# Mamba phase: new slot tables for the TensorE tiles, the output projection and the residual adds

A Trainium2 kernel in raw Bass, reviewed for correctness before it was run.

## The reference

~~~python
import numpy as np
import jax
import jax.numpy as jnp
def _softmax(x, axis=-1):
    return jax.nn.softmax(x, axis=axis)
def _gelu(x):
    return jax.nn.gelu(x, approximate=True)
def _silu(x):
    return jax.nn.silu(x)
def _sigmoid(x):
    return jax.nn.sigmoid(x)
def _layernorm(x, axis=-1, eps=1e-05):
    m = jnp.mean(x, axis=axis, keepdims=True)
    v = jnp.var(x, axis=axis, keepdims=True)
    return (x - m) / jnp.sqrt(v + eps)
def _scatter_add(tgt, idx, src, axis=0):
    return tgt.at[idx].add(src)
def _segment_sum(src, seg, n):
    return jax.ops.segment_sum(src, seg, n)
kernel_name = 'mk_perceiver_d1_seqx_r4_7b4057'
def setup_inputs(seed: int=0):
    np.random.seed(seed)
    _w = jnp.asarray
    def _rec_inputs():
        import jax
        import jax.numpy as jnp
        _rk = jax.random.key(seed)
        x = -0.0003929 + 0.9999 * jax.random.normal(jax.random.fold_in(_rk, 1), (32, 64, 512), jnp.float32)
        _lenS = 64 - jax.random.randint(jax.random.fold_in(_rk, 7), (32,), 0, max(1, 64 // 4) + 1, jnp.int32)
        _lenS2 = 256 - jax.random.randint(jax.random.fold_in(_rk, 8), (32,), 0, max(1, 256 // 4) + 1, jnp.int32)
        _ctx_2048P = jax.random.normal(jax.random.fold_in(_rk, 11), (32, 16, 512), jnp.float32)
        _ctx_2048c = jax.random.dirichlet(jax.random.fold_in(_rk, 511), 0.3 * jnp.ones((16,), jnp.float32), (32, 256))
        _ctx_2048t = jnp.einsum('bsk,bkd->bsd', _ctx_2048c, _ctx_2048P)
        _ctx_2048t = _ctx_2048t * jax.lax.rsqrt(jnp.mean(jnp.square(_ctx_2048t)) + 1e-12) * 0.953939
        ctx_2048 = -0.000514642 + 1.00011 * (_ctx_2048t + 0.3 * jax.random.normal(jax.random.fold_in(_rk, 611), (32, 256, 512), jnp.float32))
        return (x, ctx_2048)
    x, ctx_2048 = _rec_inputs()
    def _L0_xattn_setup():
        import jax, jax.numpy as jnp
        import numpy as np
        NUM_HEADS = 16
        def _qdq(x):
            s = jnp.maximum(jnp.max(jnp.abs(x), axis=-1, keepdims=True) / 127.0, 1e-08)
            return jnp.clip(jnp.round(x / s), -127.0, 127.0) * s
        key = jax.random.key(seed)
        ks = jax.random.split(key, 8)
        B, N, M, D = (2, 1024, 128, 512)
        w_std = 0.02
        return {'x': jax.random.normal(ks[0], (B, N, D), jnp.float32), 'cond': jax.random.normal(ks[1], (B, M, D), jnp.float32), 'wq': jax.random.normal(ks[2], (D, D), jnp.float32) * w_std, 'bq': jax.random.normal(ks[3], (D,), jnp.float32) * w_std, 'wkv': jax.random.normal(ks[4], (2 * D, D), jnp.float32) * w_std, 'bkv': jax.random.normal(ks[5], (2 * D,), jnp.float32) * w_std, 'wp': jax.random.normal(ks[6], (D, D), jnp.float32) * w_std, 'bp': jax.random.normal(ks[7], (D,), jnp.float32) * w_std}
    _L0_xattn_all = _L0_xattn_setup()
    _L0_xattn_in = {k: v for k, v in _L0_xattn_all.items() if k in ('wq', 'bq', 'wkv', 'bkv', 'wp', 'bp')}
    del _L0_xattn_all
    def _L0_attn_setup():
        import jax, jax.numpy as jnp
        import numpy as np
        D_MODEL = 512
        STATE = 16
        KCONV = 4
        EXPAND = 2
        D_INNER = D_MODEL * EXPAND
        EPS = 1e-05
        def _silu(v):
            return v * jax.nn.sigmoid(v)
        key = jax.random.key(seed)
        ks = jax.random.split(key, 10)
        s = 0.02
        x = jax.random.normal(ks[0], (2, 512, D_MODEL), dtype=jnp.float32)
        norm_w = jnp.ones((D_MODEL,), jnp.float32)
        in_proj_w = jax.random.normal(ks[1], (D_INNER * 2, D_MODEL), jnp.float32) * s
        conv_w = jax.random.normal(ks[2], (D_INNER, 1, KCONV), jnp.float32) * s
        conv_b = jnp.zeros((D_INNER,), jnp.float32)
        x_proj_w = jax.random.normal(ks[3], (STATE * 2 + 1, D_INNER), jnp.float32) * s
        dt_w = jax.random.normal(ks[4], (D_INNER, 1), jnp.float32) * s
        dt_b = jnp.zeros((D_INNER,), jnp.float32)
        A_log = jnp.log(jnp.broadcast_to(jnp.arange(1, STATE + 1, dtype=jnp.float32)[None, :], (D_INNER, STATE)))
        D_param = jnp.ones((D_INNER,), jnp.float32)
        out_proj_w = jax.random.normal(ks[5], (D_MODEL, D_INNER), jnp.float32) * s
        return {'x': x, 'norm_w': norm_w, 'in_proj_w': in_proj_w, 'conv_w': conv_w, 'conv_b': conv_b, 'x_proj_w': x_proj_w, 'dt_w': dt_w, 'dt_b': dt_b, 'A_log': A_log, 'D_param': D_param, 'out_proj_w': out_proj_w}
    _L0_attn_all = _L0_attn_setup()
    _L0_attn_in = {k: v for k, v in _L0_attn_all.items() if k in ('norm_w', 'in_proj_w', 'conv_w', 'conv_b', 'x_proj_w', 'dt_w', 'dt_b', 'A_log', 'D_param', 'out_proj_w')}
    del _L0_attn_all
    def _L0_ffn_setup():
        import jax, jax.numpy as jnp
        import numpy as np
        EPS = 1e-08
        def _rmsnorm(x, g):
            return g * (x * jax.lax.rsqrt(jnp.mean(x * x, axis=-1, keepdims=True) + EPS))
        def _act_quant(x):
            scale = 127.0 / jnp.clip(jnp.max(jnp.abs(x), axis=-1, keepdims=True), 0.0001, None)
            y = jnp.clip(jnp.round(x * scale), -128, 127) / scale
            return x + jax.lax.stop_gradient(y - x)
        def _ternary_quant(w):
            s = jnp.mean(jnp.abs(w))
            wq = jnp.round(jnp.tanh(w / (s + EPS))) * jnp.arctanh(s)
            return w + jax.lax.stop_gradient(wq - w)
        def _linear_bit(x, w, g):
            xq = _act_quant(_rmsnorm(x, g))
            wq = _ternary_quant(w)
            return jnp.einsum('bsd,od->bso', xq, wq)
        key = jax.random.key(seed)
        k = jax.random.split(key, 4)
        B, S, D, H = (4, 512, 512, 2048)
        std_up = float(np.sqrt(2.0 / (D + H)))
        std_dn = float(np.sqrt(2.0 / (H + D)))
        return {'x': jax.random.normal(k[0], (B, S, D), dtype=jnp.float32), 'w1': jax.random.normal(k[1], (H, D), dtype=jnp.float32) * std_up, 'g1': jnp.ones((D,), dtype=jnp.float32), 'w2': jax.random.normal(k[2], (H, D), dtype=jnp.float32) * std_up, 'g2': jnp.ones((D,), dtype=jnp.float32), 'w3': jax.random.normal(k[3], (D, H), dtype=jnp.float32) * std_dn, 'g3': jnp.ones((H,), dtype=jnp.float32)}
    _L0_ffn_all = _L0_ffn_setup()
    _L0_ffn_in = {k: v for k, v in _L0_ffn_all.items() if k in ('w1', 'g1', 'w2', 'g2', 'w3', 'g3')}
    del _L0_ffn_all
    return {'x': x, 'ctx_2048': ctx_2048, 'L0_xattn_wq': _L0_xattn_in['wq'], 'L0_xattn_bq': _L0_xattn_in['bq'], 'L0_xattn_wkv': _L0_xattn_in['wkv'], 'L0_xattn_bkv': _L0_xattn_in['bkv'], 'L0_xattn_wp': _L0_xattn_in['wp'], 'L0_xattn_bp': _L0_xattn_in['bp'], 'L0_attn_norm_w': _L0_attn_in['norm_w'], 'L0_attn_in_proj_w': _L0_attn_in['in_proj_w'], 'L0_attn_conv_w': _L0_attn_in['conv_w'], 'L0_attn_conv_b': _L0_attn_in['conv_b'], 'L0_attn_x_proj_w': _L0_attn_in['x_proj_w'], 'L0_attn_dt_w': _L0_attn_in['dt_w'], 'L0_attn_dt_b': _L0_attn_in['dt_b'], 'L0_attn_A_log': _L0_attn_in['A_log'], 'L0_attn_D_param': _L0_attn_in['D_param'], 'L0_attn_out_proj_w': _L0_attn_in['out_proj_w'], 'L0_ffn_w1': _L0_ffn_in['w1'], 'L0_ffn_g1': _L0_ffn_in['g1'], 'L0_ffn_w2': _L0_ffn_in['w2'], 'L0_ffn_g2': _L0_ffn_in['g2'], 'L0_ffn_w3': _L0_ffn_in['w3'], 'L0_ffn_g3': _L0_ffn_in['g3']}
def reference(x, ctx_2048, L0_xattn_wq, L0_xattn_bq, L0_xattn_wkv, L0_xattn_bkv, L0_xattn_wp, L0_xattn_bp, L0_attn_norm_w, L0_attn_in_proj_w, L0_attn_conv_w, L0_attn_conv_b, L0_attn_x_proj_w, L0_attn_dt_w, L0_attn_dt_b, L0_attn_A_log, L0_attn_D_param, L0_attn_out_proj_w, L0_ffn_w1, L0_ffn_g1, L0_ffn_w2, L0_ffn_g2, L0_ffn_w3, L0_ffn_g3):
    import jax
    import jax.numpy as jnp
    def _L0_xattn_ref(x, cond, wq, bq, wkv, bkv, wp, bp):
        import jax, jax.numpy as jnp
        import numpy as np
        NUM_HEADS = 16
        def _qdq(x):
            s = jnp.maximum(jnp.max(jnp.abs(x), axis=-1, keepdims=True) / 127.0, 1e-08)
            return jnp.clip(jnp.round(x / s), -127.0, 127.0) * s
        B, N, C = x.shape
        M = cond.shape[1]
        H = NUM_HEADS
        Dh = C // H
        q = _qdq(x) @ _qdq(wq).T + bq
        kv = cond @ wkv.T + bkv
        k, v = jnp.split(kv, 2, axis=-1)
        q = q.reshape(B, N, H, Dh)
        k = k.reshape(B, M, H, Dh)
        v = v.reshape(B, M, H, Dh)
        scale = 1.0 / np.sqrt(Dh)
        attn = jax.nn.softmax(jnp.einsum('bnhd,bmhd->bhnm', q, k) * scale, axis=-1)
        o = jnp.einsum('bhnm,bmhd->bnhd', attn, v).reshape(B, N, C)
        out = _qdq(o) @ _qdq(wp).T + bp
        return out
    def _L0_attn_ref(x, norm_w, in_proj_w, conv_w, conv_b, x_proj_w, dt_w, dt_b, A_log, D_param, out_proj_w):
        import jax, jax.numpy as jnp
        import numpy as np
        D_MODEL = 512
        STATE = 16
        KCONV = 4
        EXPAND = 2
        D_INNER = D_MODEL * EXPAND
        EPS = 1e-05
        def _silu(v):
            return v * jax.nn.sigmoid(v)
        residual = x
        xn = x * jax.lax.rsqrt(jnp.mean(x * x, axis=-1, keepdims=True) + EPS) * norm_w
        xz = jnp.einsum('bld,ed->ble', xn, in_proj_w)
        x_inner, z = jnp.split(xz, 2, axis=-1)
        xc = jnp.transpose(x_inner, (0, 2, 1))
        xc = jax.lax.conv_general_dilated(xc, conv_w, window_strides=(1,), padding=[(KCONV - 1, 0)], dimension_numbers=('NCH', 'OIH', 'NCH'), feature_group_count=D_INNER)
        xc = xc + conv_b[None, :, None]
        xc = _silu(jnp.transpose(xc, (0, 2, 1)))
        x_ssm = jnp.einsum('bld,ed->ble', xc, x_proj_w)
        dt = jax.nn.softplus(x_ssm[..., -1:] * dt_w[:, 0] + dt_b)
        B_p = x_ssm[..., :STATE]
        C_p = x_ssm[..., STATE:2 * STATE]
        A = -jnp.exp(A_log)
        batch = x.shape[0]
        h0 = jnp.zeros((batch, D_INNER, STATE), x.dtype)
        def step(h, inp):
            dt_t, B_t, C_t, u_t = inp
            dA = jnp.exp(dt_t[..., None] * A)
            h = dA * h + (dt_t * u_t)[..., None] * B_t[:, None, :]
            y_t = jnp.sum(h * C_t[:, None, :], axis=-1) + D_param * u_t
            return (h, y_t)
        seq_first = lambda a: jnp.swapaxes(a, 0, 1)
        _, ys = jax.lax.scan(step, h0, (seq_first(dt), seq_first(B_p), seq_first(C_p), seq_first(xc)))
        y = jnp.swapaxes(ys, 0, 1)
        y = y * _silu(z)
        return jnp.einsum('ble,de->bld', y, out_proj_w) + residual
    def _L0_ffn_ref(x, w1, g1, w2, g2, w3, g3):
        import jax, jax.numpy as jnp
        import numpy as np
        EPS = 1e-08
        def _rmsnorm(x, g):
            return g * (x * jax.lax.rsqrt(jnp.mean(x * x, axis=-1, keepdims=True) + EPS))
        def _act_quant(x):
            scale = 127.0 / jnp.clip(jnp.max(jnp.abs(x), axis=-1, keepdims=True), 0.0001, None)
            y = jnp.clip(jnp.round(x * scale), -128, 127) / scale
            return x + jax.lax.stop_gradient(y - x)
        def _ternary_quant(w):
            s = jnp.mean(jnp.abs(w))
            wq = jnp.round(jnp.tanh(w / (s + EPS))) * jnp.arctanh(s)
            return w + jax.lax.stop_gradient(wq - w)
        def _linear_bit(x, w, g):
            xq = _act_quant(_rmsnorm(x, g))
            wq = _ternary_quant(w)
            return jnp.einsum('bsd,od->bso', xq, wq)
        swish = jax.nn.silu(_linear_bit(x, w1, g1))
        x_v = _linear_bit(x, w2, g2)
        h = swish * x_v
        return _linear_bit(h, w3, g3)
    x = x + _L0_xattn_ref(_layernorm(x, axis=-1), ctx_2048, L0_xattn_wq, L0_xattn_bq, L0_xattn_wkv, L0_xattn_bkv, L0_xattn_wp, L0_xattn_bp)
    x = x + _L0_attn_ref(_layernorm(x, axis=-1), L0_attn_norm_w, L0_attn_in_proj_w, L0_attn_conv_w, L0_attn_conv_b, L0_attn_x_proj_w, L0_attn_dt_w, L0_attn_dt_b, L0_attn_A_log, L0_attn_D_param, L0_attn_out_proj_w)
    x = x + _L0_ffn_ref(_layernorm(x, axis=-1), L0_ffn_w1, L0_ffn_g1, L0_ffn_w2, L0_ffn_g2, L0_ffn_w3, L0_ffn_g3)
    return x
_drawn_inputs = setup_inputs
def setup_inputs(seed=0):
    import zlib
    import numpy as np
    out = dict(_drawn_inputs(seed))
    spreads = {'L0_attn_norm_w': (1.0, 0.6),
     'L0_attn_conv_b': (0.0, 0.494),
     'L0_attn_dt_b': (0.0, 0.8),
     'L0_attn_D_param': (1.0, 0.6),
     'L0_ffn_g1': (1.0, 0.6),
     'L0_ffn_g2': (1.0, 0.6),
     'L0_ffn_g3': (1.0, 0.6)}
    factors = {'L0_xattn_wq': 3.858,
     'L0_xattn_bq': 62.36,
     'L0_xattn_bkv': 3.455,
     'L0_attn_in_proj_w': 4.527,
     'L0_attn_conv_w': 7.063,
     'L0_attn_x_proj_w': 8.0,
     'L0_attn_dt_w': 8.0,
     'L0_attn_A_log': 8.0,
     'L0_attn_out_proj_w': 4.356,
     'L0_ffn_w1': 8.0,
     'L0_ffn_w2': 8.0,
     'L0_ffn_w3': 8.0}
    for name, (base, spread) in spreads.items():
        noise = np.random.default_rng([zlib.crc32(name.encode()), seed]).standard_normal(out[name].shape)
        drawn = base * np.exp(spread * noise) if base else spread * noise
        out[name] = jnp.asarray(drawn.astype(out[name].dtype))
    for name, factor in factors.items():
        out[name] = (out[name] * factor).astype(out[name].dtype)
    return out
~~~

## The kernel before

This version passed the check below.

Parts that the change does not touch are left out, as marked.

~~~python
from contextlib import ExitStack
import concourse.bass as bass
from concourse import mybir
F32 = mybir.dt.float32
BF16 = mybir.dt.bfloat16
F32R = mybir.dt.float32r
ALU = mybir.AluOpType
ACT = mybir.ActivationFunctionType
AX = mybir.AxisListType
P = 128
D = 512
B, L, LC = 32, 64, 256
NT = B * L
H, DH = 16, 32
DI = 1024
NS = 16
KC = 4
F = 2048
DC = D // P
U = NT // P
BU = P // L
CU = BU * LC
BLK = BU * DC
ROUND = 1.5 * 2.0 ** 23
class Chain:
# ... lines 26 to 31 left out
    def enter(self, i, per):
        self.before, self.per = self.base + self.n, per
        self.base, self.n = self.before + i * per, 0
    def leave(self, turns):
        assert self.n == self.per, (self.n, self.per)
        self.base, self.n = self.before + turns * self.per, 0
def next_place(nc):
    return -(-nc.sbuf_base // 32) * 32
def constants(nc, ctx):
    c = {}
    c["ident"] = ctx.enter_context(nc.sbuf_tensor("ident", [P, P], F32))
    c["identb"] = ctx.enter_context(nc.sbuf_tensor("identb", [P, P], BF16))
    c["ones"] = ctx.enter_context(nc.sbuf_tensor("ones", [P, P], F32))
    c["mhalf"] = ctx.enter_context(nc.sbuf_tensor("mhalf", [P, 32], F32))
    c["rounder"] = ctx.enter_context(nc.sbuf_tensor("rounder", [P, 2], F32))
    zeroed = ctx.enter_context(nc.semaphore("zeroed"))
    made = ctx.enter_context(nc.semaphore("made"))
# ... lines 49 to 64 left out
def xattn(nc, io, c, xres, statsout, w):
    with ExitStack() as ctx:
        def sb(name, shape, dt=F32):
            return ctx.enter_context(nc.sbuf_tensor(name, shape, dt))
        def sem(name):
            return ctx.enter_context(nc.semaphore(name))
        def at(name, shape, offset):
            return nc.alloc_sbuf_tensor_at(name, shape, F32, offset=offset)[:]
        WKV_BYTES = DC * 2 * D * 4
# ... lines 74 to 113 left out
        psK = ctx.enter_context(nc.psum_tensor("psK", [P, 2, 512], F32))
        psS = ctx.enter_context(nc.psum_tensor("psS", [P, 2, 512], F32))
        psT = ctx.enter_context(nc.psum_tensor("psT", [P, 512], F32))
        psO = ctx.enter_context(nc.psum_tensor("psO", [P, 2, 512], F32))
        psM = ctx.enter_context(nc.psum_tensor("psM", [P, 512], F32))
# ... lines 119 to 138 left out
        SETUP_TURNS = 2 * DC + 1
        AHEAD = 2
# ... lines 141 to 210 left out
        def _(dve):
# ... lines 212 to 297 left out
            def normalise(u):
                dve.wait_ge(on_made, 2 * u + 2)
                link(dve.tensor_tensor(on[:], on[:], bvB[:], ALU.add))
                quantise(on, omax, so, iso, oint).then_inc(oint_made, 1)
            def residual(u):
                dve.wait_ge(out_done, u + 1)
                dve.scalar_tensor_tensor(proj[:], psM[:], so[:, 0:1], swpB[:], ALU.mult, ALU.mult).then_inc(out_read, 1)
# ... lines 305 to 309 left out
                dve.bn_stats(statsout[:, bass.ds(u, 1), :].rearrange("p a d -> p (a d)"), xu)
            def unit(u, before=True, after=True):
                for i in range(BLK):
                    if i < BLK - 1:
# ... lines 314 to 316 left out
                    if i == 0 and after:
                        prepare(u + 1)
                    if i == 0 and before:
                        evacuate(u - 1, 1)
                    if i == 1 and before:
                        normalise(u - 1)
                    if i == 4:
                        evacuate(u, 0)
                    if i == 5 and after:
                        queries(u + 1)
                    if i == 7 and before:
                        residual(u - 1)
            prepare(0, True)
            queries(0, True)
            statistics(range(4, U))
            maxima(0, 0)
            unit(0, before=False)
            dve.wait_ge(rstd_made, 2)
            with dve.Fori(0, U // 2 - 1) as i:
# ... lines 336 to 341 left out
            normalise(U - 1)
            residual(U - 1)
        @block.scalar
        def _(act):
# ... lines 346 to 381 left out
            def probT_out(u, i):
# ... lines 383 to 386 left out
                act.copy(probT[:, i % 2].rearrange("p k t -> p (k t)"), psT[:]).then_inc(probT_made, 1)
            def unit(u, p, before=True, after=True):
                for i in range(BLK):
                    if i < BLK - 1:
# ... lines 391 to 396 left out
                    if i == 1 and after:
                        xintT_out(u + 1)
                    if i == 2 and before:
                        ointT_out(u - 1)
                    if i == 3 and after:
# ... lines 402 to 417 left out
            exps(0, 0)
            unit(0, 0, before=False)
            with act.Fori(0, U // 2 - 1) as i:
                for p in range(2):
# ... lines 422 to 425 left out
        def _(pe):
# ... lines 427 to 509 left out
                for j in range(2):
                    q = 2 * k + j
                    for m in range(2):
                        ins = pe.matmul(o_pairs[:, q // DC, q % DC, :], probT[:, i % 2, 2 * j + m, :],
                                        val[p][:, 2 * b + m, 2 * q:2 * q + 2, :].rearrange("p h e -> p (h e)"),
                                        start=(m == 0), stop=(m == 1))
                ins.then_inc(o_done, 1)
            def turn_o(u):
                pe.wait_ge(oint_made, u + 1)
                for m in range(DC):
                    ins = pe.transpose(psMb[:, m, :], oint[:, m * P:(m + 1) * P], c["identb"][:])
                ins.then_inc(oint_turned, 1)
            def project_o(u):
                pe.wait_ge(ointT_made, u + 1)
                for m in range(DC):
                    ins = pe.matmul(psM[:], ointT[:, m, :], wT[1][:, m, :], start=(m == 0), stop=(m == DC - 1))
                ins.then_inc(out_done, 1)
            def unit(u, p, before=True, after=True):
                zero = type(u) is int and u == 0
                for i in range(BLK):
                    if i < BLK - 1:
                        scores(u, i + 1, p)
                    elif after:
                        scores(u + 1, 0, 1 - p)
                    if after and not (zero and i < AHEAD):
                        project_kv(u + 1, i, 1 - p)
                    turn_p(u, i)
                    if i:
                        values(u, i - 1, p, first=zero)
                    elif before:
                        values(u - 1, BLK - 1, 1 - p)
                    if i == 1 and after:
                        turn_x(u + 1)
                    if i == 2 and before:
                        if after:
                            pe.wait_ge(xintT_made, u + 2)
                        else:
                            pe.wait_ge(out_read, u - 1 + 1)
                        turn_o(u - 1)
                    if i == 3 and after:
                        spread_sx(u + 1, before)
                    if i == 4 and after:
                        project_q(u + 1)
                    if i == 6 and before:
                        if after:
                            pe.wait_ge(qT_made, u + 2)
                        project_o(u - 1)
            for k in range(DC):
                project_kv(0, k, 0, True)
            for k in range(DC):
                for n in range(2 * k, 2 * k + 2):
                    turn_weights(n // DC, n % DC)
                project_kv(0, DC + k, 0, True)
            spread_swp()
            turn_x(0, True)
            spread_sx(0, False)
            project_q(0)
            for k in range(AHEAD):
                project_kv(1, k, 1)
            scores(0, 0, 0)
            unit(0, 0, before=False)
            with pe.Fori(0, U // 2 - 1) as i:
                for p in range(2):
                    unit(2 * i + 1 + p, 1 - p)
            unit(U - 1, 1, after=False)
            values(U - 1, BLK - 1, 1)
            pe.wait_ge(out_read, U - 1 + 1)
            turn_o(U - 1)
            project_o(U - 1)
TG = 2 * P
BG = TG // L
NG = NT // TG
EC = DI // P
NQ = 4
SLOTS = EC * NS // NQ
XSLOT = [7, 8, 9, 10, 11, 12, 14, 15]
ZSLOT = [13, 16, 17, 19, 22, 24, 28, 31]
TSLOT = [2, 3]
SSLOT = 21
DSLOT = 26
LAG = 2
EARLY = 4
HALF = [slice(0, EARLY), slice(EARLY, EC)]
TILES = [t[1:] for t in sorted([(t, "x", k) for k, t in enumerate(XSLOT)] + [(t, "z", k) for k, t in enumerate(ZSLOT)])]
PLACE = {tile: n % 4 for n, tile in enumerate(TILES)}
BEFORE = {tile: (TILES[n - 4], n < 4) for n, tile in enumerate(TILES)}
def mamba_tensors(nc, ctx):
    def sb(name, shape, dt=F32):
        return ctx.enter_context(nc.sbuf_tensor(name, shape, dt))
    w = {
        "win_at": next_place(nc), "win": sb("winT", [P, DC, 2 * DI]), "wout": sb("woutT", [P, EC, D]), "xproj": sb("xprojT", [P, EC, 2 * NS + 1]),
        "alog": sb("alog", [P, EC, NS]), "vec": sb("vec", [P, DC + EC * (KC + 4)]),
    }
    w["in"] = ctx.enter_context(nc.semaphore("mamba_weights_in"))
    return w
def load_win(sp, io, w):
    sp.dma_start(w["win"][:], io["win"].rearrange("(c p) k -> p c k", p=P)).then_inc(w["in"], 16)
def load_mamba(sp, io, w):
    for name in ("wout", "xproj"):
        sp.dma_start(w[name][:], io[name].rearrange("(c p) k -> p c k", p=P)).then_inc(w["in"], 16)
    sp.dma_start(w["alog"][:], io["alog"].rearrange("(c p) k -> p c k", p=P)).then_inc(w["in"], 16)
    sp.dma_start(w["vec"][:], io["vec"]).then_inc(w["in"], 16)
def mamba(nc, io, c, xres, statsin, statsout, w):
    with ExitStack() as ctx:
        def sb(name, shape, dt=F32):
            return ctx.enter_context(nc.sbuf_tensor(name, shape, dt))
        def sem(name):
            return ctx.enter_context(nc.semaphore(name))
        vec = w["vec"]
        normw = vec[:, 0:DC]
        tap = vec[:, DC:DC + EC * KC].rearrange("p (c k) -> p c k", k=KC)
        conv_b, dt_w, dt_b, skip = (vec[:, DC + EC * (KC + n):DC + EC * (KC + n + 1)] for n in range(4))
        decay = sb("decay", [P, EC, NS])
        st = sb("ln_small", [P, 6, U])
        veps, rstd, rms, rr, gain, shift = (st[:, n, :] for n in range(6))
        mv = sb("mv_mamba", [P, U, 2])
        yr = sb("yr", [P, 2, D])
        xnT = sb("xnT", [P, DC, TG])
        xpad = sb("xpad", [P, 2, BG, L + KC - 1])
        cv = sb("cv", [P, 4, TG])
        thx, thz = sb("thx", [P, 2, TG]), sb("thz", [P, 2, TG])
        uT = [sb(f"uT{p}", [P, EC, TG]) for p in range(2)]
        zs = sb("zs", [P, EC, TG])
        dtT, duT = sb("dtT", [P, EC, TG]), sb("duT", [P, EC, TG])
        xss = sb("xss", [2 * NS + 1, TG])
        dtrow = sb("dtrow", [P, TG])
        bc = sb("bc", [P, 2, NS, TG])
        dA = sb("dA", [P, 2, NQ, BG, L])
        hs = sb("hs", [P, 4, NQ, TG])
        ssm = nc.dram_tensor("ssm_rows", (2 * NS + 1, TG), F32, kind="Internal").ap()
        psY = ctx.enter_context(nc.psum_tensor("psY", [P, 2, 512], F32))
        psP = ctx.enter_context(nc.psum_tensor("psP", [P, 4, 512], F32))
        psT = ctx.enter_context(nc.psum_tensor("psT2", [P, 512], F32))
        psX = psT
        psO = ctx.enter_context(nc.psum_tensor("psO2", [P, 512], F32))
        dchain, achain, dve_turns = sem("dve_chain2"), sem("act_chain2"), sem("dve_turns2")
        sums_made, powers_made, zeros_made, aexp_made, ready = (sem(n) for n in (
            "sums_made", "powers_made", "zeros_made", "aexp_made", "ready"))
        yr_made, y_turned, xnT_made = sem("yr_made"), sem("y_turned"), sem("xnT_made")
        xt_done, zt_done, xp_done, ns_done, out_done = (sem(n) for n in (
            "xt_done", "zt_done", "xp_done", "ns_done", "out2_done"))
        xpad_made, xth_made, zth_made, xss_made, soft_made, dA_made = (sem(n) for n in (
            "xpad_made", "xth_made", "zth_made", "xss_made", "soft_made", "dA_made"))
        conv_made, u_made, zs_made, zraw_made, dt_made, scan_made, hc_made, gate_made, out_read = (sem(n) for n in (
            "conv_made", "u_made", "zs_made", "zraw_made", "dt_made", "scan_made", "hc_made", "gate_made", "out2_read"))
        du_made, dbu_made = sem("du_made"), sem("dbu_made")
        ssm_out, dtrow_in, turns = sem("ssm_out"), sem("dtrow_in"), sem("turns")
        bc_in = [sem(f"bc_in{q}") for q in range(4)]
        block = ctx.enter_context(nc.Block())
        @block.sync
        def _(sp):
            def wait(s, value):
                sp.wait_ge(s, value)
                sp.sem_inc(turns, 1)
            def rows(g, first=False):
                wait(xss_made, g + 1)
# ... lines 666 to 721 left out
        def _(dve):
# ... lines 723 to 756 left out
                acc = cv[:, k % 4, :].rearrange("p (b t) -> p b t", b=BG)
                for t in range(KC - 1):
                    ins = dve.scalar_tensor_tensor(acc, xpad[:, k % 2, :, t:t + L], tap[:, k, t:t + 1], acc, ALU.mult, ALU.add)
                    if t < KC - 2:
                        link(ins)
                ins.then_inc(conv_made, 1)
            def finish_u(g, k, p, first=False):
                dve.wait_ge(xth_made, EC * g + k + 1)
                if k == 0 and not first:
                    dve.wait_ge(out_done, 2 * (g - 1))
                dve.scalar_tensor_tensor(uT[p][:, k, :], thx[:, k % 2, :], 1.0, cv[:, k % 4, :], ALU.add, ALU.mult).then_inc(u_made, 1)
            def finish_z(g, k):
                dve.wait_ge(zth_made, EC * g + k + 1)
                if not (type(g) is int and g == 0):
                    dve.wait_ge(gate_made, EC * (g - 1) + k + 1)
                dve.scalar_tensor_tensor(zs[:, k, :], thz[:, k % 2, :], 1.0, psP[:, PLACE["z", k], 0:TG], ALU.add, ALU.mult).then_inc(zs_made, 1)
            def dt_raw(g, half):
                dve.wait_ge(dtrow_in, 16 * g + 16)
                for k in range(EC)[HALF[half]]:
                    ins = dve.tensor_scalar(dtT[:, k, :], dtrow[:], dt_w[:, k:k + 1], dt_b[:, k:k + 1], ALU.mult, ALU.add)
                ins.then_inc(zraw_made, 1)
            def softplus(g, half):
                r = HALF[half]
                dve.wait_ge(soft_made, 2 * g + half + 1)
                dve.scalar_tensor_tensor(dtT[:, r, :], dtT[:, r, :], 0.0, duT[:, r, :], ALU.max, ALU.add).then_inc(dt_made, 1)
            def scan(g, s):
                n = SLOTS * g + s + 1
                dve.wait_ge(dA_made, n)
                dve.wait_ge(dbu_made, n)
                h = hs[:, s % 4].rearrange("p n t -> p (n t)")
                dve.tensor_tensor_scan(h, dA[:, s % 2].rearrange("p n b t -> p (n b t)"), h, 0.0,
                                       ALU.mult, ALU.add).then_inc(scan_made, 1)
            def read_out(g, s):
                q = s % 4
                dve.wait_ge(scan_made, SLOTS * g + s + 1)
                dve.tensor_tensor(hs[:, s % 4], hs[:, s % 4], bc[:, 1, q * NQ:(q + 1) * NQ, :], ALU.mult).then_inc(hc_made, 1)
            def gate(g, k, p):
                dve.wait_ge(ns_done, SLOTS * g + 4 * (k + 1))
                u = uT[p][:, k, :]
                link(dve.scalar_tensor_tensor(u, u, skip[:, k:k + 1], psY[:, k % 2, 0:TG], ALU.mult, ALU.add))
                dve.scalar_tensor_tensor(u, u, 0.5, zs[:, k, :], ALU.mult, ALU.mult).then_inc(gate_made, 1)
            def residual(g, a):
                dve.wait_ge(out_done, 2 * g + a + 1)
                v = bass.ds(2 * g + a, 1)
                x = xres[:, v, :].rearrange("p a d -> p (a d)")
                dve.tensor_tensor(x, x, psO[:], ALU.add).then_inc(out_read, 1)
                dve.wait_ge(out_read, 2 * g + a + 1)
                dve.sem_inc(dve_turns, 1)
                dve.bn_stats(statsout[:, v, :].rearrange("p a d -> p (a d)"), x)
            def prepare(g, s, p):
                first = type(g) is int and g < 2
                if s == 0:
                    norm(g, type(g) is int and g == 0)
                if s - LAG - 1 in XSLOT:
                    convolve(g, XSLOT.index(s - LAG - 1))
                if s - LAG - 3 in XSLOT:
                    finish_u(g, XSLOT.index(s - LAG - 3), p, first)
                if s - LAG - 1 in ZSLOT:
                    finish_z(g, ZSLOT.index(s - LAG - 1))
                if s in (DSLOT, SLOTS):
                    dt_raw(g, s // SLOTS)
                if s in (DSLOT + 3, SLOTS + 4):
                    softplus(g, s // SLOTS)
            def group(g, p, before=True, after=True):
                for s in range(SLOTS):
                    if s < SLOTS - 1:
                        scan(g, s + 1)
                    elif after:
                        scan(g + 1, 0)
                    read_out(g, s)
                    if s == 1 and before:
                        gate(g - 1, EC - 1, 1 - p)
                    if s > 1 and s % 4 == 1:
                        gate(g, s // 4 - 1, p)
                    prepare(g, s + SLOTS, p)
                    if before and s in (6, 9):
                        residual(g - 1, (s - 6) // 3)
                    if after:
                        prepare(g + 1, s, 1 - p)
            for s in range(SLOTS):
                prepare(0, s, 0)
            scan(0, 0)
            group(0, 0, before=False)
            with dve.Fori(0, NG // 2 - 1) as i:
                ch.enter(i, 2 * 24)
                for p in (1, 0):
                    group(2 * i + 2 - p, p)
            ch.leave(NG // 2 - 1)
            group(NG - 1, 1, after=False)
            gate(NG - 1, EC - 1, 1)
            residual(NG - 1, 0)
            residual(NG - 1, 1)
        @block.scalar
        def _(act):
            ch = Chain(act, achain)
            act.wait_ge(w["in"], 80)
            act.activation(decay[:], w["alog"][:], ACT.Exp).then_inc(aexp_made, 1)
            act.wait_ge(zeros_made, 2)
            act.wait_ge(ready, 1)
            def decays(g, s, p):
                if s in (0, 4 * EARLY):
                    act.wait_ge(dt_made, 2 * g + 1 + s // (4 * EARLY))
                if not (type(g) is int and g == 0 and s < 2):
                    act.wait_ge(scan_made, SLOTS * g + s - 1)
                k = s // 4
                d = dtT[:, k, :].rearrange("p (b t) -> p b t", b=BG)[:, :, 1:L]
                for n in range(NQ):
                    m = s % 4 * NQ + n
                    ins = act.activation(dA[:, s % 2, n, :, 1:L], d, ACT.Exp, scale=decay[:, k, m:m + 1])
                ins.then_inc(dA_made, 1)
            def soften(g, half, part):
                r = HALF[half]
                if part == 0:
                    act.wait_ge(zraw_made, 2 * g + half + 1)
                    if not (type(g) is int and g == 0):
                        act.wait_ge(dbu_made, SLOTS * g - (1 - half) * 4 * (EC - EARLY))
                    ch.link(act.activation(duT[:, r, :], dtT[:, r, :], ACT.Abs))
                if part == 1:
                    ch.link(act.activation(duT[:, r, :], duT[:, r, :], ACT.Exp, scale=-1.0))
                if part == 2:
                    act.activation(duT[:, r, :], duT[:, r, :], ACT.Ln, bias=1.0).then_inc(soft_made, 1)
            def prepare(g, s, p):
                zero = type(g) is int and g == 0
                t = s - LAG
                if t in TSLOT:
                    a = TSLOT.index(t)
                    act.wait_ge(y_turned, 2 * g + a + 1)
                    act.copy(xnT[:, :, a * P:(a + 1) * P], psT[:].rearrange("p (c t) -> p c t", c=DC)).then_inc(xnT_made, 1)
                if t in XSLOT:
                    k = XSLOT.index(t)
                    act.wait_ge(xt_done, EC * g + k + 1)
                    if k > 1 or not zero:
                        act.wait_ge(conv_made, EC * g + k - 1)
                    if k > 3 or not zero:
                        act.wait_ge(u_made, EC * g + k - 3)
                    src = psP[:, PLACE["x", k], 0:TG]
                    act.copy(xpad[:, k % 2, :, KC - 1:], src.rearrange("p (b t) -> p b t", b=BG))
                    act.activation(cv[:, k % 4, :], src, ACT.Identity, bias=conv_b[:, k:k + 1],
                                   scale=tap[:, k, KC - 1:KC]).then_inc(xpad_made, 1)
                if t - 2 in XSLOT:
                    k = XSLOT.index(t - 2)
                    act.wait_ge(conv_made, EC * g + k + 1)
                    if k > 1 or not zero:
                        act.wait_ge(u_made, EC * g + k - 1)
                    act.activation(thx[:, k % 2, :], cv[:, k % 4, :], ACT.Tanh).then_inc(xth_made, 1)
                if t in ZSLOT:
                    k = ZSLOT.index(t)
                    act.wait_ge(zt_done, EC * g + k + 1)
                    if k > 1 or not zero:
                        act.wait_ge(zs_made, EC * g + k - 1)
                    act.activation(thz[:, k % 2, :], psP[:, PLACE["z", k], 0:TG], ACT.Tanh, scale=0.5).then_inc(zth_made, 1)
                if t == SSLOT:
                    act.wait_ge(xp_done, g + 1)
                    if not zero:
# ... lines 911 to 915 left out
            def group(g, p, after=True):
                for s in range(SLOTS):
                    if s < SLOTS - 1:
                        decays(g, s + 1, p)
                    elif after:
                        decays(g + 1, 0, 1 - p)
                    prepare(g, s + SLOTS, p)
                    if after:
                        prepare(g + 1, s, 1 - p)
            for s in range(SLOTS):
                prepare(0, s, 0)
            decays(0, 0, 0)
            group(0, 0)
            with act.Fori(0, NG // 2 - 1) as i:
                ch.enter(i, 2 * 4)
                for p in (1, 0):
                    group(2 * i + 2 - p, p)
            ch.leave(NG // 2 - 1)
            group(NG - 1, 1, after=False)
        @block.tensor
        def _(pe):
            def add_states(g, s):
                pe.wait_ge(hc_made, SLOTS * g + s + 1)
                k = s // 4
                if s % 4 == 0 and not (type(g) is int and g == 0 and k < 2):
                    pe.wait_ge(gate_made, EC * g + k - 1)
                for n in range(NQ):
                    ins = pe.matmul(psY[:, k % 2, 0:TG], c["ident"][:], hs[:, s % 4, n, :],
                                    start=(s % 4 == 0 and n == 0), stop=(s % 4 == 3 and n == NQ - 1))
                ins.then_inc(ns_done, 1)
            def project_out(g, a, part, p):
                if part == 0:
                    pe.wait_ge(gate_made, EC * (g + 1))
                    if not (type(g) is int and g == 0 and a == 0):
                        pe.wait_ge(out_read, 2 * g + a)
                for k in range(3 * part, min(3 * part + 3, EC)):
                    ins = pe.matmul(psO[:], uT[p][:, k, a * P:(a + 1) * P], w["wout"][:, k, :],
                                    start=(k == 0), stop=(k == EC - 1))
                if part == 2:
                    ins.then_inc(out_done, 1)
            def prepare(g, s, p):
                zero = type(g) is int and g == 0
                if s in TSLOT:
                    a = TSLOT.index(s)
                    pe.wait_ge(yr_made, 2 * g + a + 1)
                    if a:
                        pe.wait_ge(xnT_made, 2 * g + a)
                    elif not zero:
                        pe.wait_ge(xss_made, g)
                    for m in range(DC):
                        ins = pe.transpose(psT[:, m * P:(m + 1) * P], yr[:, a, m * P:(m + 1) * P], c["ident"][:])
                    ins.then_inc(y_turned, 1)
                for kind, slots, done in (("x", XSLOT, xt_done), ("z", ZSLOT, zt_done)):
                    if s in slots:
                        k = slots.index(s)
                        if s == XSLOT[0]:
                            pe.wait_ge(xnT_made, 2 * g + 2)
                        (was, m), back = BEFORE[kind, k]
                        if not (zero and back):
                            pe.wait_ge(xpad_made if was == "x" else zs_made, EC * (g - back) + m + 1)
                        for m in range(DC):
                            r = (k if kind == "x" else EC + k) * P
                            ins = pe.matmul(psP[:, PLACE[kind, k], 0:TG], w["win"][:, m, r:r + P], xnT[:, m, :],
                                            start=(m == 0), stop=(m == DC - 1))
                        ins.then_inc(done, 1)
                if s == SSLOT:
                    pe.wait_ge(u_made, EC * (g + 1))
                    if not zero:
                        pe.wait_ge(xss_made, g)
                    for k in range(EC):
                        ins = pe.matmul(psX[0:2 * NS + 1, 0:TG], w["xproj"][:, k, :], uT[p][:, k, :],
                                        start=(k == 0), stop=(k == EC - 1))
                    ins.then_inc(xp_done, 1)
            def group(g, p, before=True, after=True):
                for s in range(SLOTS):
                    if before and 2 <= s < 8:
                        project_out(g - 1, (s - 2) // 3, (s - 2) % 3, 1 - p)
                    if after:
                        prepare(g + 1, s, 1 - p)
                    add_states(g, s)
            pe.wait_ge(ready, 1)
            for s in range(SLOTS):
                prepare(0, s, 0)
            group(0, 0, before=False)
            with pe.Fori(0, NG // 2 - 1) as i:
                for p in (1, 0):
                    group(2 * i + 2 - p, p)
            group(NG - 1, 1, after=False)
            for a in range(2):
                for part in range(3):
                    project_out(NG - 1, a, part, 1)
HC = F // 512
HK = F // P
EPS_W = 1e-8
HBANK = [2, 0, 1, 2]
ABANK = [0, 1]
def ffn_weights(nc, io, c, wb, coef):
    with ExitStack() as ctx:
        def sb(name, shape, dt=F32):
            return ctx.enter_context(nc.sbuf_tensor(name, shape, dt))
        def sem(name):
            return ctx.enter_context(nc.semaphore(name))
        raw = [sb(f"w{j}_raw", [P, 4 * F]) for j in range(3)]
        sums, mean, inv, lns = sb("w_sums", [P, 3]), sb("w_mean", [P, 3]), sb("w_inv", [P, 3]), sb("w_lns", [P, 2, 3])
        psW = ctx.enter_context(nc.psum_tensor("psW", [P, 3], F32))
        w_in = [sem(f"w{j}_in") for j in range(3)]
        summed, spread, mean_made, tanh_made, ln_made, chain, wb_made = (sem(n) for n in (
            "summed", "spread", "mean_made", "tanh_made", "ln_made", "w_chain", "wb_made"))
        flat = [wb[0][:].rearrange("p c k -> p (c k)"), wb[1][:].rearrange("p c k -> p (c k)"),
                wb[2][:].rearrange("p c k -> p (c k)")]
        with nc.Block() as block:
            @block.sync
            def _(sp):
                for j, n in enumerate((DC, DC, HK)):
                    sp.dma_start(raw[j][:].rearrange("p (c k) -> p c k", c=n),
                                 io[f"w{j + 1}"].rearrange("(c p) k -> p c k", p=P)).then_inc(w_in[j], 16)
            @block.vector
            def _(dve):
                link = Chain(dve, chain).link
                for j in range(3):
                    dve.wait_ge(w_in[j], 16)
                    dve.tensor_reduce(sums[:, j:j + 1], raw[j][:], AX.X, ALU.add, apply_absolute_value=True).then_inc(summed, 1)
                    dve.wait_ge(spread, j + 1)
                    dve.tensor_scalar(mean[:, j:j + 1], psW[:, j:j + 1], 1.0 / (F * D), None, ALU.mult).then_inc(mean_made, 1)
                    dve.wait_ge(mean_made, 2 * j + 1)
                    link(dve.tensor_scalar(inv[:, j:j + 1], mean[:, j:j + 1], EPS_W, None, ALU.add))
                    dve.reciprocal(inv[:, j:j + 1], inv[:, j:j + 1]).then_inc(mean_made, 1)
                    if j:
                        dve.wait_ge(tanh_made, j)
                        dve.tensor_scalar(flat[j - 1], raw[j - 1][:], ROUND, ROUND, ALU.add, ALU.subtract)
                dve.wait_ge(tanh_made, 3)
                dve.tensor_scalar(flat[2], raw[2][:], ROUND, ROUND, ALU.add, ALU.subtract)
                dve.wait_ge(ln_made, 2)
                link(dve.tensor_tensor(lns[:, 0, :], lns[:, 0, :], lns[:, 1, :], ALU.subtract))
                link(dve.tensor_scalar(mean[:], lns[:, 0, :], 0.5, None, ALU.mult))
                dve.tensor_scalar(coef[:, 0:1], mean[:, 0:1], 0.5, None, ALU.mult)
                dve.tensor_copy(coef[:, 2:3], mean[:, 2:3])
                dve.tensor_scalar(coef[:, 1:2], mean[:, 0:1], mean[:, 1:2], 0.5, ALU.mult, ALU.mult)
            @block.tensor
            def _(pe):
                for j in range(3):
                    pe.wait_ge(summed, j + 1)
                    if j:
                        pe.wait_ge(mean_made, 2 * j - 1)
                    pe.matmul(psW[:, j:j + 1], c["ones"][:], sums[:, j:j + 1], start=True, stop=True).then_inc(spread, 1)
            @block.scalar
            def _(act):
                for j in range(3):
                    act.wait_ge(mean_made, 2 * j + 2)
                    act.activation(raw[j][:], raw[j][:], ACT.Tanh, scale=inv[:, j:j + 1]).then_inc(tanh_made, 1)
                act.activation(lns[:, 0, :], mean[:], ACT.Ln, bias=1.0).then_inc(ln_made, 1)
                act.activation(lns[:, 1, :], mean[:], ACT.Ln, bias=1.0, scale=-1.0).then_inc(ln_made, 1)
def ffn(nc, io, c, xres, statsin, wb, coef):
    with ExitStack() as ctx:
        def sb(name, shape, dt=F32):
            return ctx.enter_context(nc.sbuf_tensor(name, shape, dt))
        def sem(name):
            return ctx.enter_context(nc.semaphore(name))
# ... lines 1074 to 1092 left out
        psT = ctx.enter_context(nc.psum_tensor("psT3", [P, 3, 512], F32))
        psG = ctx.enter_context(nc.psum_tensor("psG", [P, 2, 512], F32))
        psU = ctx.enter_context(nc.psum_tensor("psU", [P, 2, 512], F32))
        psD = ctx.enter_context(nc.psum_tensor("psD", [P, 512], F32))
# ... lines 1097 to 1272 left out
        def _(act):
# ... lines 1274 to 1302 left out
            def hidden_turned(u, s):
# ... lines 1304 to 1306 left out
                act.activation(hT[:, 4 * s:4 * s + 4, :].rearrange("p c t -> p (c t)"), psT[:, HBANK[s], :], ACT.Identity,
                               bias=rounder[:, 1:2]).then_inc(hT_made, 1)
            def unit(u, before=True, after=True, first=False):
                gates(u, 1, first)
                if before:
                    hidden_out(u - 1, type(u) is int and u == 1)
                if after:
# ... lines 1314 to 1318 left out
                if after:
                    inputs_turned(u + 1)
                if before:
                    hidden_turned(u - 1, 0)
                    hidden_turned(u - 1, 1)
                squares(u, 2)
                squares(u, 3)
                if after:
                    gates(u + 1, 0)
                if before:
                    hidden_turned(u - 1, 2)
                    hidden_turned(u - 1, 3)
# ... lines 1331 to 1333 left out
            gates(0, 0, True)
            unit(0, before=False, first=True)
            unit(1)
            with act.Fori(2, U - 1) as u:
# ... lines 1338 to 1416 left out
def program(nc, io, phases=3):
    with ExitStack() as ctx:
        xres = ctx.enter_context(nc.sbuf_tensor("xres", [P, U, D], F32))
        stats1 = ctx.enter_context(nc.sbuf_tensor("stats_mamba", [P, U, 6], F32))
        stats2 = ctx.enter_context(nc.sbuf_tensor("stats_ffn", [P, U, 6], F32))
# ... lines 1422 to 1426 left out
        wb = [ctx.enter_context(nc.sbuf_tensor(f"w{j}b", [P, n, F * DC // n], BF16)) for j, n in enumerate((DC, DC, HK))]
        coef = ctx.enter_context(nc.sbuf_tensor("coef", [P, 3], F32))
        ffn_weights(nc, io, c, wb, coef)
        ffn(nc, io, c, xres, stats2, wb, coef)
def kernel(**inputs):
# ... lines 1432 to 1457 left out
    for name, v in laid.items():
        arrays["in_" + name] = np.ascontiguousarray(v)
        io[name] = nc.dram_tensor("in_" + name, v.shape, mybir.dt.from_np(v.dtype), kind="ExternalInput").ap()
    io["out"] = nc.dram_tensor("out_x", (NT, D), F32, kind="ExternalOutput").ap()
# ... lines 1462 to 1465 left out
~~~

## The change

The change re-times the work inside each 32-slot group of the Mamba phase. The input transposes move one slot earlier, and the sixteen x and z projection tiles are spread over different slots, with one z tile and one x tile placed early. The two halves of the output projection and their residual adds get explicit tables, `OSLOT` and `RSLOT`, so that the second half starts only after the first residual has released `psO`. The aim is to even out TensorE's load per slot and shorten its waits on the other engines.

~~~diff
--- before.py
+++ after.py
@@ -581,13 +581,15 @@
 NG = NT // TG
 EC = DI // P
 NQ = 4
 SLOTS = EC * NS // NQ
-XSLOT = [7, 8, 9, 10, 11, 12, 14, 15]
-ZSLOT = [13, 16, 17, 19, 22, 24, 28, 31]
-TSLOT = [2, 3]
-SSLOT = 21
+XSLOT = [6, 10, 11, 12, 13, 14, 15, 16]
+ZSLOT = [5, 17, 18, 19, 20, 24, 27, 30]
+TSLOT = [1, 2]
+SSLOT = 22
 DSLOT = 26
+OSLOT = [2, 3, 4, 7, 8, 9]
+RSLOT = [6, 11]
 LAG = 2
 EARLY = 4
 HALF = [slice(0, EARLY), slice(EARLY, EC)]
 TILES = [t[1:] for t in sorted([(t, "x", k) for k, t in enumerate(XSLOT)] + [(t, "z", k) for k, t in enumerate(ZSLOT)])]
@@ -828,10 +830,10 @@
                         gate(g - 1, EC - 1, 1 - p)
                     if s > 1 and s % 4 == 1:
                         gate(g, s // 4 - 1, p)
                     prepare(g, s + SLOTS, p)
-                    if before and s in (6, 9):
-                        residual(g - 1, (s - 6) // 3)
+                    if before and s in RSLOT:
+                        residual(g - 1, RSLOT.index(s))
                     if after:
                         prepare(g + 1, s, 1 - p)
             for s in range(SLOTS):
                 prepare(0, s, 0)
@@ -987,10 +989,10 @@
                                         start=(k == 0), stop=(k == EC - 1))
                     ins.then_inc(xp_done, 1)
             def group(g, p, before=True, after=True):
                 for s in range(SLOTS):
-                    if before and 2 <= s < 8:
-                        project_out(g - 1, (s - 2) // 3, (s - 2) % 3, 1 - p)
+                    if before and s in OSLOT:
+                        project_out(g - 1, OSLOT.index(s) // 3, OSLOT.index(s) % 3, 1 - p)
                     if after:
                         prepare(g + 1, s, 1 - p)
                     add_states(g, s)
             pe.wait_ge(ready, 1)
~~~

## The check

The check is the build for the chip, then a run in the instruction-level simulator with its race detector on. The run must end, and the outputs must be finite and agree with the reference within bounds. The ways it can end:

A. it passes
B. a data race: two accesses to the same memory (SBUF, PSUM or DRAM) that nothing orders, a PSUM bank conflict among them
C. a semaphore race: a wait that different increments can meet, or an increment or clear that is not ordered with a wait and can change what the wait sees
D. deadlock or hang: instructions wait on each other for ever, whether the build finds the cycle, the simulator stops, or the run times out
E. NaN or inf turns up in an output or on the way
F. wrong values: finite, but they differ from the reference by more than the check allows
G. a read of memory that was never written or still holds another tile's data, or an access out of bounds
H. the build refuses the kernel: no space, an operand or instruction that the hardware rules do not allow, or a check of the builder such as low-precision accumulation
I. the chip stops the program with an error

## The review, before the run

The slot tables drive three engines, so each wait tied to a slot has to be checked again.

**PSUM tiles of `psP`.** In slot order the tiles are z0(5), x0(6), x1(10), x2(11), x3(12), x4(13), x5(14), x6(15), x7(16), z1(17), z2(18), z3(19), z4(20), z5(24), z6(27), z7(30). `PLACE` and `BEFORE` are derived from this order, so the bank reuse waits follow. x3 waits for z0's `zs_made`, which DVE gives at 8. x4 waits for x0's `xpad_made`, which ACT gives at 8. z4 at 20 waits for x7, released at 18. z0 of the next group waits for z4, released at 23. x2 at 11 waits for the previous z7, released at 33, which is slot 1 of the next group. These are safe and leave no cycle.

**`zs` reuse.** `finish_z` runs at slot+3 and waits for the previous group's `gate_made`. z0 runs at 8 against gate 0 at 5. z4 runs at 23 against gate 4 at 21. z6 runs at 30 against gate 6 at 29. z7 runs at slot 1, after `gate(g - 1, EC - 1, 1 - p)` in the same iteration. Safe.

**x chain.** x7 is evacuated at 18, convolved at 19, passed through tanh at 20 and finished at 21. `SSLOT` = 22 waits for `u_made` = 8(g+1). Safe. The link counts per group are unchanged, so `ch.enter` still matches.

**Output projection.** Half 0 uses slots 2–4 and its residual is at 6. Half 1 starts at 7 on `out_read`, and its residual is at 11. `finish_u` for x0 also falls at 11, after that residual, so `uT` is not overwritten before `out_done`. Safe.

**`psT` and `psX`.** The transpose at slot 1 still waits for `xss_made`, and the second transpose waits for `xnT_made` 2g+1. Safe.

**`xnT`, the least trusted place.** ACT writes it in two halves, at its iterations 3 and 4 (`TSLOT` + `LAG`), and each copy increments `xnT_made`. PE reads all 256 columns as `xnT[:, m, :]` for every x and z tile. The only wait for both halves is `if s == XSLOT[0]: pe.wait_ge(xnT_made, 2 * g + 2)`.

Previously `XSLOT[0]` = 7 was the first tile of either kind. Now z0 is at slot 5 and `XSLOT[0]` is 6, so z0's four matmuls issue before that wait. The strongest earlier `xnT_made` wait on PE is 2g+1, from the second transpose. That covers columns 0–127 only.

Other waits could order the second half by accident:
- In group 0, `not (zero and back)` is false for z0, so it has no bank wait. PE goes straight from the second transpose to the matmuls, while ACT's copy cannot start until that transpose raises `y_turned` to 2.
- In later groups z0 waits for z4 of the previous group, which is old work.
- `add_states(g-1, 4)` waits for `hc_made`. That reaches back through `scan(g-1, 5)` to `decays(g-1, 5)`, which ACT issues in iteration 4 before the second copy. It does not cover the copy.
- `y_turned` is raised before the z0 matmuls, so it does not order the copy after them either.

Thus PE's read of `xnT[:, :, 128:256]` and ACT's write of it are unordered in every group. The Trainium skill's "Trainium Architecture — The Big Picture" states that engines run separate instruction streams and synchronise only through semaphores. PE's order relative to ACT's copy is therefore not given by the slot numbers.

On a chip, which has no race detector, z0 could take stale columns, giving wrong or non-finite values in group 0. With the detector on, the unordered pair should be reported first. The repair is to put the wait at the earlier of `XSLOT[0]` and `ZSLOT[0]`.

A 3%, B 86%, C 1%, D 2%, E 3%, F 2%, G 2%, H 1%, I 0%.

Forecast: B

## The result

The version failed with a data race.

~~~text
RaceCondition: Single-core race (core 0)
WRITE(xnT) without proper synchronization with prior op READ(xnT) which is PE instruction #3322, but this WRITE is only synchronized with PE instructions through #3321.
Prior Instruction I-6169 :  PE Matmult out=[dt.float32@psP_set:[[2048, 128], [1, 256]]] in=[dt.float32@xnT_set:[[1024, 128], [1, 256]], dt.float32@winT_set+1024:[[8192, 128], [1, 128]]] start_tensor_calc=True stop_tensor_calc=False tile_size=(128, 128) tile_position=(0, 0) 
Current Instruction I-4846 : ACT TensorCopy wait:S[y_turned]>=2 out=[dt.float32@xnT_set+128:[[1024, 128], [256, 4], [1, 128]]] in=[dt.float32@psT2_set:[[512, 128], [1, 512]]]  update:S[xnT_made]++1
~~~

## The repair

A later version passed the same check. Against the failing version:

~~~diff
--- before.py
+++ after.py
@@ -876,18 +876,20 @@
                 if part == 1:
                     ch.link(act.activation(duT[:, r, :], duT[:, r, :], ACT.Exp, scale=-1.0))
                 if part == 2:
                     act.activation(duT[:, r, :], duT[:, r, :], ACT.Ln, bias=1.0).then_inc(soft_made, 1)
             def prepare(g, s, p):
                 zero = type(g) is int and g == 0
                 t = s - LAG
                 if t in TSLOT:
                     a = TSLOT.index(t)
+                    if a == 0 and not zero:
+                        act.wait_ge(zt_done, EC * g)
                     act.wait_ge(y_turned, 2 * g + a + 1)
                     act.copy(xnT[:, :, a * P:(a + 1) * P], psT[:].rearrange("p (c t) -> p c t", c=DC)).then_inc(xnT_made, 1)
                 if t in XSLOT:
                     k = XSLOT.index(t)
                     act.wait_ge(xt_done, EC * g + k + 1)
                     if k > 1 or not zero:
                         act.wait_ge(conv_made, EC * g + k - 1)
                     if k > 3 or not zero:
                         act.wait_ge(u_made, EC * g + k - 3)
@@ -964,19 +966,19 @@
                         pe.wait_ge(xnT_made, 2 * g + a)
                     elif not zero:
                         pe.wait_ge(xss_made, g)
                     for m in range(DC):
                         ins = pe.transpose(psT[:, m * P:(m + 1) * P], yr[:, a, m * P:(m + 1) * P], c["ident"][:])
                     ins.then_inc(y_turned, 1)
                 for kind, slots, done in (("x", XSLOT, xt_done), ("z", ZSLOT, zt_done)):
                     if s in slots:
                         k = slots.index(s)
-                        if s == XSLOT[0]:
+                        if s == min(XSLOT + ZSLOT):
                             pe.wait_ge(xnT_made, 2 * g + 2)
                         (was, m), back = BEFORE[kind, k]
                         if not (zero and back):
                             pe.wait_ge(xpad_made if was == "x" else zs_made, EC * (g - back) + m + 1)
                         for m in range(DC):
                             r = (k if kind == "x" else EC + k) * P
                             ins = pe.matmul(psP[:, PLACE[kind, k], 0:TG], w["win"][:, m, r:r + P], xnT[:, m, :],
                                             start=(m == 0), stop=(m == DC - 1))
                         ins.then_inc(done, 1)
~~~

## Which parts matter

Each of these was run through the same check:

- only the part of the repair at lines 885 to 885 (from `act.wait_ge(y_turned, 2 * g + a + 1)`) of the failing version: failed with a data race, as before
- only the part of the repair at lines 973 to 973 (from `if s == XSLOT[0]:`) of the failing version: passed the check

## Why

**The fault.** ACT fills `xnT` in two halves with `act.copy(xnT[:, :, a * P:(a + 1) * P], ...).then_inc(xnT_made, 1)`. Every x and z tile on PE reads all 256 columns through `xnT[:, m, :]`. The one wait that covers both halves stands under `if s == XSLOT[0]:`, as `pe.wait_ge(xnT_made, 2 * g + 2)`.

In the old table slot 7 was both `XSLOT[0]` and the earliest slot of either kind, so every later tile on PE sat behind that wait. The new tables put z0 at slot 5 and x0 at slot 6. The test is false at slot 5, so z0's four matmuls come before the wait.

**The message, decoded.**
- The write waits for `S[y_turned]>=2`. The code waits for `2 * g + a + 1`, so this is g = 0, a = 1. The output at `xnT_set+128` is the second half.
- The read has weights at `winT_set+1024`. For a z tile, `r = (EC + k) * P`, and (8 + 0) × 128 = 1024, so k = 0 and m = 0. `start_tensor_calc=True` agrees. The output at the start of `psP` is bank 0, which is `PLACE` of the first tile, z0.

In group 0's opening `prepare` calls, PE does this:
1. At slot 1 it turns the first half.
2. At slot 2 it waits for `xnT_made` of 1, turns the second half and raises `y_turned` to 2.
3. Slots 3 and 4 issue nothing on PE.
4. At slot 5 z0's first matmul issues with no wait, because `zero and back` is true and the bank wait is skipped.

ACT's second copy waits only for `y_turned`. It is therefore ordered after the second batch of transposes and not against the matmul that follows them. This fits "through #3321" followed by #3322.

The detector names the copy as a write against an earlier read because the matmul came first in that run. The code wants the reverse order: the copy produces columns 128–255 and z0 consumes them.

**The repair.** `if s == min(XSLOT + ZSLOT):` evaluates to slot 5. PE then waits for `xnT_made` of 2g + 2 before z0, and all later tiles follow in PE order. That count is reached only when both copies of group g have completed, so every tile now reads finished data. This is a cure: it restores the missing producer-to-consumer order. Run alone, this part passed.

It adds no cycle: the run with this part alone ended and passed. PE raises `y_turned` before it reaches the wait, so the `y_turned` wait of ACT's second copy does not need anything that PE issues after it.

The other part, `act.wait_ge(zt_done, EC * g)` at a = 0, orders the first copy of a group after the previous group's z tiles. Run alone, it failed with a data race, as before. It is skipped when `zero` is true, which is the group that the message names.

It is not needed for later groups either. The previous group's last z tile is issued at slot 30, before the next group's transposes on the same engine. The Trainium skill's "PSUM — Partial Sum Buffer" says matmuls complete in program order, so `y_turned` already implies that the old reads are done.

**Not settled.** The run stopped in group 0. By the code, later groups lack the same order, but no run reported them separately. The PE numbering was matched by reasoning and no listing of it is printed. No run shows whether the new tables are faster.

## On a chip

It would do harm on a chip: z0 can stream columns 128–255 of `xnT` before ACT has written them, so it would use bytes from before the phase in group 0, and possibly the previous group's tokens later, with nothing to report it. This rests on the code and on the Trainium skill's "Trainium Architecture — The Big Picture", which says that engines synchronise only through semaphores; how often the timing would go wrong on a chip was not run.

## The review in hindsight

The review was right in both cause and letter. The deciding step was to take the guard `if s == XSLOT[0]` together with the new numbers: "Now z0 is at slot 5 and `XSLOT[0]` is 6, so z0's four matmuls issue before that wait."

It then looked for another path that might order the second half by accident: the bank wait, `add_states`, `y_turned`, and the 2g+1 wait of the second transpose. It found that each falls short. The group 0 case it worked out is the one the tool reported, and its repair, the earlier of `XSLOT[0]` and `ZSLOT[0]`, is what the passing part does.

One small gap is that it did not write out the reverse hazard on `xnT`, the next group's first copy against the previous group's last z tile at slot 30. PE order and `y_turned` close that path, and the repair without the extra `zt_done` wait passed.

## What to carry to other kernels

When a schedule table changes, list every wait that hangs on one named entry such as `XSLOT[0]`, and check that the entry is still the first consumer over all the tables that read the buffer. Tie such a wait to the minimum over the slots of all consumers on the engine that waits; a consumer on another engine needs an order of its own. For a buffer filled in parts, compare the count that the first reader has waited for with the number of parts it reads: here 2g + 1 covered only one half of two.
